# Transposing the layer-normalised activations by SP crossbar DMA instead of TensorE from chunk 1 on

A Trainium2 kernel in raw Bass, reviewed for correctness before it was run.

## The reference

~~~python
import numpy as np
import jax
import jax.numpy as jnp
def _softmax(x, axis=-1):
    return jax.nn.softmax(x, axis=axis)
def _gelu(x):
    return jax.nn.gelu(x, approximate=True)
def _silu(x):
    return jax.nn.silu(x)
def _sigmoid(x):
    return jax.nn.sigmoid(x)
def _layernorm(x, axis=-1, eps=1e-05):
    m = jnp.mean(x, axis=axis, keepdims=True)
    v = jnp.var(x, axis=axis, keepdims=True)
    return (x - m) / jnp.sqrt(v + eps)
def _scatter_add(tgt, idx, src, axis=0):
    return tgt.at[idx].add(src)
def _segment_sum(src, seg, n):
    return jax.ops.segment_sum(src, seg, n)
kernel_name = 'mk_xattn_seq_d1_seqx_r2_0a49e6'
def setup_inputs(seed: int=0):
    np.random.seed(seed)
    _w = jnp.asarray
    def _rec_inputs():
        import jax
        import jax.numpy as jnp
        _rk = jax.random.key(seed)
        x = -0.0005207 + 1.001 * jax.random.normal(jax.random.fold_in(_rk, 1), (8, 1024, 512), jnp.float32)
        _lenS = 1024 - jax.random.randint(jax.random.fold_in(_rk, 7), (8,), 0, max(1, 1024 // 4) + 1, jnp.int32)
        _lenS2 = 64 - jax.random.randint(jax.random.fold_in(_rk, 8), (8,), 0, max(1, 64 // 4) + 1, jnp.int32)
        _ctx_1024P = jax.random.normal(jax.random.fold_in(_rk, 11), (8, 16, 512), jnp.float32)
        _ctx_1024c = jax.random.dirichlet(jax.random.fold_in(_rk, 511), 0.3 * jnp.ones((16,), jnp.float32), (8, 64))
        _ctx_1024t = jnp.einsum('bsk,bkd->bsd', _ctx_1024c, _ctx_1024P)
        _ctx_1024t = _ctx_1024t * jax.lax.rsqrt(jnp.mean(jnp.square(_ctx_1024t)) + 1e-12) * 0.953939
        ctx_1024 = 4.13588e-05 + 0.999923 * (_ctx_1024t + 0.3 * jax.random.normal(jax.random.fold_in(_rk, 611), (8, 64, 512), jnp.float32))
        return (x, ctx_1024)
    x, ctx_1024 = _rec_inputs()
    def _L0_xattn_setup():
        import jax, jax.numpy as jnp
        import numpy as np
        B, S, R, D, H, FF = (2, 512, 4, 512, 16, 2048)
        HD = D // H
        NEG_INF = jnp.float32(-jnp.inf)
        def _layer_norm(x, g, b, eps=1e-05):
            m = jnp.mean(x, axis=-1, keepdims=True)
            v = jnp.mean((x - m) ** 2, axis=-1, keepdims=True)
            return (x - m) * jax.lax.rsqrt(v + eps) * g + b
        def _forward(query, context, wq, wk, wv, bq, bk, bv, wo, bo, ln1_g, ln1_b, ln2_g, ln2_b, w1, b1, w2, b2):
            Bq, Sq, Dm = query.shape
            Sc = context.shape[1]
            hd = Dm // H
            q = _layer_norm(query, ln1_g, ln1_b)
            qh = (q @ wq + bq).reshape(Bq, Sq, H, hd)
            kh = (context @ wk + bk).reshape(Bq, Sc, H, hd)
            vh = (context @ wv + bv).reshape(Bq, Sc, H, hd)
            scale = 1.0 / jnp.sqrt(jnp.float32(hd))
            scores = jnp.einsum('bqhd,bkhd->bhqk', qh, kh) * scale
            pos_in_block = jnp.arange(Sc) % Sq
            allowed = pos_in_block[None, :] <= jnp.arange(Sq)[:, None]
            scores = jnp.where(allowed[None, None, :, :], scores, NEG_INF)
            probs = jax.nn.softmax(scores, axis=-1)
            o = jnp.einsum('bhqk,bkhd->bqhd', probs, vh).reshape(Bq, Sq, Dm)
            attn_out = o @ wo + bo
            x = query + attn_out
            h = _layer_norm(x, ln2_g, ln2_b)
            ff = jax.nn.gelu(h @ w1 + b1, approximate=False) @ w2 + b2
            return x + ff
        key = jax.random.key(seed)
        ks = jax.random.split(key, 10)
        sc = 0.02
        return {'query': jax.random.normal(ks[0], (B, S, D), dtype=jnp.float32), 'context': jax.random.normal(ks[1], (B, S * R, D), dtype=jnp.float32), 'wq': jax.random.normal(ks[2], (D, D), dtype=jnp.float32) * sc, 'wk': jax.random.normal(ks[3], (D, D), dtype=jnp.float32) * sc, 'wv': jax.random.normal(ks[4], (D, D), dtype=jnp.float32) * sc, 'bq': jnp.zeros((D,), jnp.float32), 'bk': jnp.zeros((D,), jnp.float32), 'bv': jnp.zeros((D,), jnp.float32), 'wo': jax.random.normal(ks[5], (D, D), dtype=jnp.float32) * sc, 'bo': jnp.zeros((D,), jnp.float32), 'ln1_g': jnp.ones((D,), jnp.float32), 'ln1_b': jnp.zeros((D,), jnp.float32), 'ln2_g': jnp.ones((D,), jnp.float32), 'ln2_b': jnp.zeros((D,), jnp.float32), 'w1': jax.random.normal(ks[6], (D, FF), dtype=jnp.float32) * sc, 'b1': jnp.zeros((FF,), jnp.float32), 'w2': jax.random.normal(ks[7], (FF, D), dtype=jnp.float32) * sc, 'b2': jnp.zeros((D,), jnp.float32)}
    _L0_xattn_all = _L0_xattn_setup()
    _L0_xattn_in = {k: v for k, v in _L0_xattn_all.items() if k in ('wq', 'wk', 'wv', 'bq', 'bk', 'bv', 'wo', 'bo', 'ln1_g', 'ln1_b', 'ln2_g', 'ln2_b', 'w1', 'b1', 'w2', 'b2')}
    del _L0_xattn_all
    return {'x': x, 'ctx_1024': ctx_1024, 'L0_xattn_wq': _L0_xattn_in['wq'], 'L0_xattn_wk': _L0_xattn_in['wk'], 'L0_xattn_wv': _L0_xattn_in['wv'], 'L0_xattn_bq': _L0_xattn_in['bq'], 'L0_xattn_bk': _L0_xattn_in['bk'], 'L0_xattn_bv': _L0_xattn_in['bv'], 'L0_xattn_wo': _L0_xattn_in['wo'], 'L0_xattn_bo': _L0_xattn_in['bo'], 'L0_xattn_ln1_g': _L0_xattn_in['ln1_g'], 'L0_xattn_ln1_b': _L0_xattn_in['ln1_b'], 'L0_xattn_ln2_g': _L0_xattn_in['ln2_g'], 'L0_xattn_ln2_b': _L0_xattn_in['ln2_b'], 'L0_xattn_w1': _L0_xattn_in['w1'], 'L0_xattn_b1': _L0_xattn_in['b1'], 'L0_xattn_w2': _L0_xattn_in['w2'], 'L0_xattn_b2': _L0_xattn_in['b2']}
def reference(x, ctx_1024, L0_xattn_wq, L0_xattn_wk, L0_xattn_wv, L0_xattn_bq, L0_xattn_bk, L0_xattn_bv, L0_xattn_wo, L0_xattn_bo, L0_xattn_ln1_g, L0_xattn_ln1_b, L0_xattn_ln2_g, L0_xattn_ln2_b, L0_xattn_w1, L0_xattn_b1, L0_xattn_w2, L0_xattn_b2):
    import jax
    import jax.numpy as jnp
    def _L0_xattn_ref(query, context, wq, wk, wv, bq, bk, bv, wo, bo, ln1_g, ln1_b, ln2_g, ln2_b, w1, b1, w2, b2):
        import jax, jax.numpy as jnp
        import numpy as np
        B, S, R, D, H, FF = (2, 512, 4, 512, 16, 2048)
        HD = D // H
        NEG_INF = jnp.float32(-jnp.inf)
        def _layer_norm(x, g, b, eps=1e-05):
            m = jnp.mean(x, axis=-1, keepdims=True)
            v = jnp.mean((x - m) ** 2, axis=-1, keepdims=True)
            return (x - m) * jax.lax.rsqrt(v + eps) * g + b
        def _forward(query, context, wq, wk, wv, bq, bk, bv, wo, bo, ln1_g, ln1_b, ln2_g, ln2_b, w1, b1, w2, b2):
            Bq, Sq, Dm = query.shape
            Sc = context.shape[1]
            hd = Dm // H
            q = _layer_norm(query, ln1_g, ln1_b)
            qh = (q @ wq + bq).reshape(Bq, Sq, H, hd)
            kh = (context @ wk + bk).reshape(Bq, Sc, H, hd)
            vh = (context @ wv + bv).reshape(Bq, Sc, H, hd)
            scale = 1.0 / jnp.sqrt(jnp.float32(hd))
            scores = jnp.einsum('bqhd,bkhd->bhqk', qh, kh) * scale
            pos_in_block = jnp.arange(Sc) % Sq
            allowed = pos_in_block[None, :] <= jnp.arange(Sq)[:, None]
            scores = jnp.where(allowed[None, None, :, :], scores, NEG_INF)
            probs = jax.nn.softmax(scores, axis=-1)
            o = jnp.einsum('bhqk,bkhd->bqhd', probs, vh).reshape(Bq, Sq, Dm)
            attn_out = o @ wo + bo
            x = query + attn_out
            h = _layer_norm(x, ln2_g, ln2_b)
            ff = jax.nn.gelu(h @ w1 + b1, approximate=False) @ w2 + b2
            return x + ff
        return _forward(query, context, wq, wk, wv, bq, bk, bv, wo, bo, ln1_g, ln1_b, ln2_g, ln2_b, w1, b1, w2, b2)
    x = _L0_xattn_ref(x, ctx_1024, L0_xattn_wq, L0_xattn_wk, L0_xattn_wv, L0_xattn_bq, L0_xattn_bk, L0_xattn_bv, L0_xattn_wo, L0_xattn_bo, L0_xattn_ln1_g, L0_xattn_ln1_b, L0_xattn_ln2_g, L0_xattn_ln2_b, L0_xattn_w1, L0_xattn_b1, L0_xattn_w2, L0_xattn_b2)
    return x
_drawn_inputs = setup_inputs
def setup_inputs(seed=0):
    import zlib
    import numpy as np
    out = dict(_drawn_inputs(seed))
    spreads = {'L0_xattn_bq': (0.0, 0.8),
     'L0_xattn_bk': (0.0, 0.8),
     'L0_xattn_bv': (0.0, 0.1),
     'L0_xattn_bo': (0.0, 0.1),
     'L0_xattn_ln1_g': (1.0, 0.6),
     'L0_xattn_ln1_b': (0.0, 0.8),
     'L0_xattn_ln2_g': (1.0, 0.2),
     'L0_xattn_ln2_b': (0.0, 0.342),
     'L0_xattn_b1': (0.0, 0.1),
     'L0_xattn_b2': (0.0, 0.1)}
    factors = {'L0_xattn_wq': 6.651, 'L0_xattn_wk': 6.537}
    for name, (base, spread) in spreads.items():
        noise = np.random.default_rng([zlib.crc32(name.encode()), seed]).standard_normal(out[name].shape)
        drawn = base * np.exp(spread * noise) if base else spread * noise
        out[name] = jnp.asarray(drawn.astype(out[name].dtype))
    for name, factor in factors.items():
        out[name] = (out[name] * factor).astype(out[name].dtype)
    return out
~~~

## The kernel before

This version passed the check below.

Parts that the change does not touch are left out, as marked.

~~~python
from contextlib import ExitStack
import numpy as np
import concourse.bass as bass
from concourse import mybir
F32 = mybir.dt.float32
F16 = mybir.dt.float16
BF16 = mybir.dt.bfloat16
I32 = mybir.dt.int32
ALU = mybir.AluOpType
ACT = mybir.ActivationFunctionType
AX_X = mybir.AxisListType.X
AX_XY = mybir.AxisListType.XY
P = 128
D = 512
KT = D // P
HEADS = 16
HD = D // HEADS
GH = P // HD
BATCH = 8
SQ = 1024
SC = 64
NCTX = BATCH * SC
FF = 2048
NJ = FF // P
CHUNK = 512
TT = CHUNK // P
HALF = CHUNK // 2
NCHUNK = BATCH * SQ // CHUNK
NPAIR = HEADS // 2
EPS = 1e-5
MASKED = -(2.0 ** 120)
TINY = 1e-18
LN_SCALE = 2.0 ** 10
PROB_SCALE = 2.0 ** 14
LN_BOUND = D
LAG = 3
GROUPS = NJ + LAG
PLAN = {
    0: [("T", 0)], 2: [("T", 1)], 4: [("T", 2), ("T", 3)],
    7: [("Q", 0), ("Q", 1), ("Q", 2), ("Q", 3)],
    8: [("S", 0)], 10: [("S", 1)], 11: [("E", 0), ("E", 1)], 12: [("S", 2)],
    13: [("U", 0), ("U", 1)], 14: [("S", 3)],
    15: [("Z", 0), ("Z", 1), ("L", 0), ("L", 1), ("E", 2), ("E", 3)],
    16: [("U", 2), ("U", 3)],
    18: [("Z", 2)], 19: [("Z", 3), ("L", 2), ("L", 3)],
    20: [("V", 0), ("V", 1)], 23: [("V", 2), ("V", 3)],
    25: [("O", 0), ("O", 1), ("O", 2), ("O", 3)],
    27: [("H", 0)], 28: [("H", 1)], 29: [("N", 0), ("N", 1)], 30: [("H", 2)],
    31: [("H", 3), ("N", 2), ("N", 3)], 33: [("A", 0), ("A", 1)],
}
PLAN_FIRST = {
    0: [("Q", 0)], 1: [("Q", 1)], 2: [("Q", 2)], 3: [("Q", 3)],
    4: [("S", 0)], 5: [("W", 2)], 6: [("S", 1), ("E", 0), ("U", 0)], 7: [("W", 3)],
    8: [("S", 2), ("E", 1), ("U", 1)], 9: [("S", 3), ("E", 2), ("U", 2)], 10: [("E", 3), ("U", 3)],
    12: [("Z", 0), ("L", 0)], 13: [("Z", 1), ("L", 1)], 14: [("Z", 2), ("L", 2)], 15: [("Z", 3), ("L", 3)],
    16: [("V", 0), ("V", 1)], 17: [("V", 2), ("V", 3)],
    18: [("O", 0)], 19: [("O", 1)], 20: [("O", 2)], 21: [("O", 3)],
    22: [("H", 0)], 23: [("H", 1)], 24: [("H", 2)], 25: [("H", 3)],
    27: [("N", 0), ("N", 1)], 28: [("N", 2), ("N", 3)], 30: [("A", 0), ("A", 1)],
}
W2_SUMS_AT = (0, 1, 20, 21)
BIAS_ROWS_AT, BIAS_COLUMNS_AT = 0, 2
SCALES_AT = 3
CONV_FROM = 12
W2_SCALES_AT = 26
def wait(eng, sem, value):
    if isinstance(value, int) and value <= 0:
        return
    eng.wait_ge(sem, value)
def cross_attention_block(nc, x, context, wq, wk, wv, bq, bk, bv, wo, bo,
                          ln1_g, ln1_b, ln2_g, ln2_b, w1, b1, w2, b2, out):
    x_tiles = x.rearrange("b (n p) d -> (b n) p d", p=P)
    out_tiles = out.rearrange("b (n p) d -> (b n) p d", p=P)
    ctx_rows = context.rearrange("b s d -> (b s) d").rearrange("(n p) d -> p n d", p=P)
    with ExitStack() as ctx:
        def sb(name, shape, dt):
            return ctx.enter_context(nc.sbuf_tensor(name, shape, dt))
        def sem(name):
            return ctx.enter_context(nc.semaphore(name))
        wq_hi, wq_lo = (sb(n, [P, KT, D], F16) for n in ("wq_hi", "wq_lo"))
        wo_hi, wo_lo = (sb(n, [P, KT, D], F16) for n in ("wo_hi", "wo_lo"))
        PIECE = KT * D
# ... lines 83 to 98 left out
        ARENA = 34 * D
# ... lines 100 to 105 left out
        NG = 4
# ... lines 107 to 112 left out
        pT_blocks = [p.bitcast(F16).rearrange("p (b n) -> p b n", n=P) for p in probs]
        pT = prob_words.bitcast(F16).rearrange("p (t a g n) -> p t a g n", t=TT, a=2, g=NPAIR)
        x1_a = carve(TT * D)
        hT_a = carve(KT * CHUNK)
        gelu_at = used[0]
        gelu_full = [carve(CHUNK) for _ in range(2)]
        g_pair = [carve(CHUNK).bitcast(F16).rearrange("p (a n) -> p a n", a=2) for _ in range(NG)]
        raw2_at = used[0]
        x1_b = carve(TT * D)
        hT_b = carve(KT * CHUNK)
        x1 = [v.rearrange("p (t n) -> p t n", t=TT) for v in (x1_a, x1_b)]
        hT = [v.bitcast(F16).rearrange("p (a k n) -> p a k n", a=2, k=KT) for v in (hT_a, hT_b)]
        def raw(at, n):
            return arena[:, at + n * PIECE:at + (n + 1) * PIECE].rearrange("p (k n) -> p k n", k=KT)
        ctx_raw, wk_raw, wv_raw, wq_raw, wo_raw = (raw(raw_at, n) for n in range(5))
        unused = arena[:, gelu_at + PIECE:gelu_at + PIECE + PIECE // 2].bitcast(BF16)
        w2_raw += [raw(raw2_at, n) for n in range(N2 // 2)]
        x_sb = sb("x_sb", [P, TT, D], F32)
        xhat = sb("xhat", [P, 2, D], F32)
        act_T = sb("act_T", [P, 2, KT, CHUNK], F16)
        aT_hi, aT_lo = act_T[:, 0], act_T[:, 1]
        qT_words = sb("qT", [P, 2 * KT * CHUNK], F16)
        qT = qT_words[:, :].rearrange("p (a k n) -> p a k n", a=2, k=KT)
        phl = qT_words[:, :].rearrange("p (t a n) -> p t a n", t=2, a=2)
        qT_hi, qT_lo = qT[:, 0], qT[:, 1]
        kT_sb = sb("kT_sb", [P, 2, KT, NCTX], F16)
        v_sb = sb("v_sb", [P, 2, BATCH, D], F16)
        bo_row = sb("bo_row", [P, D], F32)
        b2_row = sb("b2_row", [P, D], F32)
        ident = sb("ident", [P, P], F32)
        ident_bf = sb("ident_bf", [P, P], BF16)
        causal = sb("causal", [P, HEADS // 2, SC], BF16)
        mask_k = sb("mask_k", [P, 2], F16)
        mask_v = sb("mask_v", [P, 2 * HD], F16)
        W2_ORDER = (2, 3, 0, 1)
        NV = 6 * KT + NJ
# ... lines 149 to 158 left out
        ROUNDS = (slice(MC, MQ), slice(MQ, MO), slice(MO, M2), slice(M2, M2 + N2))
# ... lines 160 to 178 left out
        ff2_ps = ctx.enter_context(nc.psum_tensor("ff2_ps", [P, TT, D], F32))
        ff1_ps = ctx.enter_context(nc.psum_tensor("ff1_ps", [P, 2, CHUNK], F32))
        at_ps = ctx.enter_context(nc.psum_tensor("at_ps", [P, 2, CHUNK], F32))
# ... lines 182 to 203 left out
        conv_hi = sem("conv_hi")
        conv_lo = sem("conv_lo")
        kv_ps = sem("kv_ps")
        wv_scaled = sem("wv_scaled")
        wv_out = sem("wv_out")
        kv_full_set, kv_hi, kv_out = (sem(n) for n in ("kv_full_set", "kv_hi", "kv_out"))
        v_biased = sem("v_biased")
        v_moved = sem("v_moved")
        x_loaded = [sem(f"x_loaded{t}") for t in range(TT)]
        out_stored = [sem(f"out_stored{t}") for t in range(TT)]
        ln_mv, ln_ve, ln_rstd, ln_out = (sem(n) for n in ("ln_mv", "ln_ve", "ln_rstd", "ln_out"))
        xb_set = sem("xb_set")
        x1b_set = sem("x1b_set")
        blk_set = sem("blk_set")
        (t_ps, q_ps, s_ps, v_ps, o_ps, h_ps, ff1_done, ff2_done) = (sem(n) for n in (
            "t_ps", "q_ps", "s_ps", "v_ps", "o_ps", "h_ps", "ff1_done", "ff2_done"))
        moves_begun = sem("moves_begun")
        z_moved = [sem(f"z_moved{t}") for t in range(TT)]
        t_hi, t_lo, q_out, q_hi, q_lo, s_max, s_sub, e_set, s_sum, s_rec, p_norm = (sem(n) for n in (
            "t_hi", "t_lo", "q_out", "q_hi", "q_lo", "s_max", "s_sub", "e_set", "s_sum", "s_rec", "p_norm"))
        z_hi, z_lo, v_hi, v_lo, x1_set, h_hi, h_lo, g_full, g_hi, g_lo, out_set = (sem(n) for n in (
            "z_hi", "z_lo", "v_hi", "v_lo", "x1_set", "h_hi", "h_lo", "g_full", "g_hi", "g_lo", "out_set"))
        ctxT_banks = [ff2_ps[:, k, :] for k in range(KT)]
        conversions = []
        def convert_pieces(raw_w, scale_at, hi, lo):
            for k in range(KT):
                conversions.append((raw_w[:, k], scale_at(k), hi[:, k], lo[:, k]))
            return len(conversions)
        CONV_K = convert_pieces(wk_raw, lambda k: col(AK), wk_hi, wk_lo)
        CONV_Q = convert_pieces(wq_raw, lambda k: gs1[:, k:k + 1], wq_hi, wq_lo)
        CONV_O = convert_pieces(wo_raw, lambda k: col(AO), wo_hi, wo_lo)
# ... lines 235 to 241 left out
        CONV_FIRST = len(conversions)
# ... lines 243 to 260 left out
        def halves(c, t):
            return ff2_ps[:, 0:2, :] if isinstance(c, int) and c == 0 and t % 2 else at_ps[:, :, :]
        def slots(eng, slot, loads=False):
            slot(0, 0, True, False, 0)
            slot(1, 1, True, True, None)
# ... lines 266 to 274 left out
        def _(sp):
            sp.dma_start(ctx_raw, ctx_rows).then_inc(ctx_loaded, 16)
            sp.dma_start(wk_raw, wk.rearrange("(k p) n -> p k n", p=P)).then_inc(w_loaded[W_K], 16)
            row = 0
            for v in (bq, bk, ln1_g, ln1_b, ln2_g, ln2_b, b1):
                n = v.shape[0] // P
                sp.dma_start(vec_rows[row:row + n, :], v.rearrange("(k p) -> k p", p=P)).then_inc(vecs_loaded, 16)
                row += n
            sp.dma_start(wv_raw, wv.rearrange("(k p) n -> p k n", p=P)).then_inc(w_loaded[W_V], 16)
            sp.dma_start(bv_row, bv.rearrange("(a n) -> a n", a=1).to_broadcast([P, D])).then_inc(bv_loaded, 16)
            sp.dma_start(wq_raw, wq.rearrange("(k p) n -> p k n", p=P)).then_inc(w_loaded[W_Q], 16)
            for t in range(TT):
                sp.dma_start(x_sb[:, t], x_tiles[t]).then_inc(x_loaded[t], 16)
            for v, dst in ((bo, bo_row[:, :]), (b2, b2_row[:, :])):
                sp.dma_start(dst, v.rearrange("(a n) -> a n", a=1).to_broadcast([P, D])).then_inc(rows_loaded, 16)
            sp.dma_start(wo_raw, wo.rearrange("(k p) n -> p k n", p=P)).then_inc(w_loaded[W_O], 16)
            for n in range(N1):
                sp.dma_start(w1_raw[n], w1[:, n * D:(n + 1) * D].rearrange("(k p) n -> p k n", p=P)
# ... lines 293 to 298 left out
            def move_values(n, batches):
                even, odd = slice(batches.start, batches.stop, 2), slice(batches.start + 1, batches.stop, 2)
                sp.wait_ge(kv_out, KT + batches.stop // 2)
                for a in range(2):
                    for half in (slice(0, SC), slice(SC, P)):
                        sp.dma_start(v_sb[half, a, odd, :], v_sb[SC:P, a, even, :]).then_inc(v_moved, 16)
                sp.wait_ge(v_moved, (6 * n + 4) * 16)
                for a in range(2):
                    sp.dma_start(v_sb[SC:P, a, even, :], v_sb[0:SC, a, even, :]).then_inc(v_moved, 16)
            move_values(0, slice(0, 2))
            move_values(1, slice(2, BATCH))
            for n in W2_ORDER[2:]:
                load_w2(n)
            def move_probs(c, t):
                sp.wait_ge(z_lo, 4 * c + t + 1)
                sp.sem_inc(moves_begun, 1)
                sp.dma_start_transpose(pT_blocks[t],
                                       phl[:, t % 2].rearrange("p a n -> p (a n)")).then_inc(z_moved[t], 16)
            def slot(c, par, attn, ff, batch):
                if attn:
                    for t in range(TT):
                        move_probs(c, t)
                if not isinstance(c, int) or c < NCHUNK - 1:
                    for t in range(TT):
                        sp.wait_ge(x1_set, 4 * c + t + 1)
                        sp.dma_start(x_sb[:, t], x_tiles[4 * c + (TT + t)]).then_inc(x_loaded[t], 16)
                if ff:
                    for t in range(TT):
                        sp.wait_ge(out_set, 4 * c + (t + 1 - TT))
                        sp.dma_start(out_tiles[4 * c + (t - TT)], x1[1 - par][:, t]).then_inc(out_stored[t], 16)
            slots(sp, slot, loads=True)
            for t in range(TT):
                sp.wait_ge(out_stored[t], 16 * NCHUNK)
        @block.gpsimd
        def _(pool):
            nc.gpsimd.memset(ident[:, :], 0.0).then_inc(pool_chain, 1)
            nc.gpsimd.memset(causal[:, :, :], 0.0).then_inc(pool_chain, 1)
            pool.wait_ge(pool_chain, 2)
# ... lines 337 to 340 left out
            def reduce_maxima(n):
                if n < len(ROUNDS) - 1:
                    pool.wait_ge(max_ready[n], 1)
                nc.gpsimd.partition_all_reduce(gmax[:, ROUNDS[n]], maxima[:, ROUNDS[n]], P,
# ... lines 345 to 350 left out
            for k in range(KT):
                pool.wait_ge(wv_scaled, k + 1)
                nc.gpsimd.tensor_tensor(wv_lo[:, k], wv_raw[:, k], wv_hi[:, k], ALU.subtract).then_inc(wv_out, 1)
            reduce_maxima(1)
            pool.wait_ge(const_dve, 2)
# ... lines 356 to 367 left out
            for n in range(2):
                values_bias(n)
                values_low(n)
            def slot(c, par, attn, ff, batch):
                first = isinstance(c, int) and c == 0
                def key_blocks():
# ... lines 374 to 385 left out
                def add_bo():
                    for t in range(TT):
                        pool.wait_ge(ln_out, 8 * c + t + 1)
                        nc.gpsimd.tensor_tensor(x_sb[:, t], x_sb[:, t], bo_row[:, :], ALU.add).then_inc(xb_set, 1)
                def normalise(t):
                    pool.wait_ge(s_rec, 4 * c + t + 1)
# ... lines 392 to 394 left out
                def add_b2():
                    pool.wait_ge(ln_out, 8 * c)
                    for t in range(TT):
                        nc.gpsimd.tensor_tensor(x1[1 - par][:, t], x1[1 - par][:, t], b2_row[:, :], ALU.add
# ... lines 399 to 436 left out
        def _(act):
            def convert(n):
                src, scale, hi, lo = conversions[n]
                for piece in range(N2):
                    if n == conv_w2[piece] - KT:
                        act.wait_ge(conv_lo, conv_w1[piece])
                    if n == conv_w1[piece] - KT and piece >= N1 // 2:
                        act.wait_ge(conv_lo, conv_w2[piece - N1 // 2])
                nc.scalar.activation(hi, src, ACT.Copy, scale=scale).then_inc(conv_hi, 1)
            def magnitudes(n, sums_before):
                act.wait_ge(w_loaded[n], 16)
                wait(act, sums_ready, sums_before)
                src, column = (wo_raw, MO) if n == W_O else (w2_raw[n - W_2], M2 + n - W_2)
                nc.scalar.activation(unused, src.rearrange("p k n -> p (k n)"), ACT.Abs,
                                     accum_out=maxima[:, column:column + 1]).then_inc(sums_ready, 1)
            def bias_rows(n, width, into):
                act.wait_ge(bias_rows_ps[n], 1)
                nc.scalar.activation(into, bias_bank[n][:, 0:width], ACT.Copy).then_inc(bias_rows_set[n], 1)
            act.wait_ge(ctxT_ps, 1)
            act.wait_ge(scales_ready[0], 1)
            for k in range(KT):
                nc.scalar.activation(ctxT_hi[:, k], ctxT_banks[k], ACT.Copy, scale=col(AC)).then_inc(ctx_hi, 1)
                convert(k)
            bias_rows(0, P, q_full[0][:, 0:P])
            for k in range(KT):
                nc.scalar.activation(wv_hi[:, k], wv_raw[:, k], ACT.Copy, scale=col(AV))
                nc.scalar.activation(wv_raw[:, k], wv_raw[:, k], ACT.Copy, scale=col(AV)).then_inc(wv_scaled, 1)
            act.wait_ge(kv_scales_ready, 1)
            for m in range(KT):
                act.wait_ge(kv_ps, m + 1)
                if m >= 2:
                    act.wait_ge(kv_out, m - 1)
                for into, done in ((kv_full[m % 2], kv_full_set), (kT_sb[:, 0, m], kv_hi)):
                    nc.scalar.activation(into, ff1_ps[:, m % 2, :], ACT.Identity,
                                         bias=bkp[:, m:m + 1], scale=col(CK)).then_inc(done, 1)
            def step(c, par, kind, t):
                bank = at_ps[:, t % 2, :]
                if kind in "TH":
                    if kind == "H" and t == 0 and isinstance(c, int) and c == 1:
                        act.wait_ge(conv_lo, len(conversions))
                    done, into, hi = (t_ps, t_hi, aT_hi) if kind == "T" else (h_ps, h_hi, hT[par][:, 0])
                    act.wait_ge(done, 4 * c + t + 1)
                    nc.scalar.activation(hi[:, :, t * P:(t + 1) * P], bank.rearrange("p (k n) -> p k n", k=KT),
                                         ACT.Copy).then_inc(into, 1)
                elif kind == "Q":
                    act.wait_ge(q_ps, 4 * c + t + 1)
                    wait(act, q_lo, 4 * c + (t - 1))
                    nc.scalar.activation(q_full[t % 2], bank, ACT.Identity, bias=bqp[:, t:t + 1],
                                         scale=col(CQ)).then_inc(q_out, 1)
                elif kind == "W":
                    values_full(t)
                    values_high(t)
                elif kind == "E":
                    act.wait_ge(s_sub, 4 * c + t + 1)
                    nc.scalar.activation(probs[t], probs[t], ACT.Exp, scale=col(CE)).then_inc(e_set, 1)
                elif kind == "Z":
                    act.wait_ge(p_norm, 4 * c + t + 1)
                    if t < 2:
                        act.wait_ge(s_ps, 4 * c + TT)
                        wait(act, z_moved[t + 2], 16 * c)
                    else:
                        act.wait_ge(z_moved[t - 2], 16 * c + 16)
                    nc.scalar.activation(phl[:, t % 2, 0], probs[t], ACT.Copy, scale=PROB_SCALE).then_inc(z_hi, 1)
                elif kind == "V":
                    act.wait_ge(v_ps, 4 * c + t + 1)
# ... lines 502 to 510 left out
            def values_high(n):
                act.wait_ge(v_biased, n + 1)
                nc.scalar.activation(v_sb[:, 0, 2 * n], kv_full[n % 2], ACT.Copy).then_inc(kv_hi, 1)
            step(0, 0, "T", 0)
            step(0, 0, "T", 1)
# ... lines 516 to 524 left out
            magnitudes(W_O, 0)
            def slot(c, par, attn, ff, batch):
                first = isinstance(c, int) and c == 0
                for g in range(GROUPS):
# ... lines 529 to 532 left out
                    if ff and g < NJ:
                        act.wait_ge(ff1_done, NJ * c + (g + 1 - NJ))
                        if g >= 2:
                            act.wait_ge(g_lo, NJ * c + (g - 1 - NJ))
                        else:
                            wait(act, g_lo, NJ * c + (-NJ))
                        nc.scalar.activation(gelu_full[g % 2], ff1_ps[:, g % 2, :], ACT.Gelu,
                                             bias=b1p[:, g:g + 1], scale=col(C1)).then_inc(g_full, 1)
                    for position in (2 * g, 2 * g + 1):
                        if attn:
                            for kind, t in plan(c, position):
                                step(c, par, kind, t)
                        for n in conversions_at(c, position):
                            convert(n)
                        if first and position in W2_SUMS_AT:
                            n = W2_SUMS_AT.index(position)
                            magnitudes(W_2 + W2_ORDER[n], n + 1)
                if first:
                    act.wait_ge(scales_ready[3], 1)
            slots(act, slot)
        @block.vector
        def _(dve):
            links = [0]
            def link(ins):
                links[0] += 1
                ins.then_inc(chain, 1)
                dve.wait_ge(chain, links[0])
            nc.vector.memset(mask_k[:, :], 0.0).then_inc(chain, 1)
            nc.vector.memset(mask_v[:, :], 0.0).then_inc(chain, 1)
            nc.vector.memset(minus_half[:, :], -0.5).then_inc(chain, 1)
            links[0] += 3
            dve.wait_ge(chain, 3)
# ... lines 565 to 570 left out
            dve.wait_ge(const_set, 1)
            nc.vector.tensor_copy(ident_bf[:, :], ident[:, :]).then_inc(const_dve, 1)
            def norm_stats(c, n, src):
                nc.vector.bn_stats(stats[:, n, :], src)
                nc.vector.drain()
                nc.vector.bn_aggr(mv[:, n, :], stats[:, n, :]).then_inc(ln_mv, 1)
                dve.wait_ge(ln_mv, 8 * c + n + 1)
                nc.vector.tensor_scalar(ve[:, n:n + 1], mv[:, n, 1:2], EPS, LN_SCALE ** -2, ALU.add, ALU.mult
                                        ).then_inc(ln_ve, 1)
            def norm_apply(c, n, src):
                dve.wait_ge(ln_rstd, 8 * c + n + 1)
                k = n % TT
                if n < 2:
                    wait(dve, h_ps, 4 * c + (n - 1))
                elif n < TT:
                    dve.wait_ge(t_ps, 4 * c + (n - 1))
                elif k < 2:
                    dve.wait_ge(t_ps, 4 * c + (k + 3))
                else:
                    dve.wait_ge(h_ps, 4 * c + (k - 1))
                nc.vector.tensor_scalar(xhat[:, k % 2, :], src, mv[:, n, 0:1], rstd[:, n:n + 1],
                                        ALU.subtract, ALU.mult).then_inc(ln_out, 1)
            def low(lo, src, factor, hi, done):
                nc.vector.scalar_tensor_tensor(lo, src, factor, hi, ALU.mult, ALU.subtract).then_inc(done, 1)
            def convert(n):
                src, scale, hi, lo = conversions[n]
                dve.wait_ge(conv_hi, n + 1)
                low(lo, src, scale, hi, conv_lo)
            def absmax(n, src, axis=AX_X, done=None):
                nc.vector.tensor_reduce(maxima[:, n:n + 1], src, axis, ALU.max, apply_absolute_value=True
                                        ).then_inc(done or chain, 1)
                links[0] += done is None
            dve.wait_ge(ctx_loaded, 16)
            absmax(MC, ctx_raw, AX_XY)
            dve.wait_ge(w_loaded[W_K], 16)
# ... lines 606 to 615 left out
            absmax(MBV, bv_row, done=max_ready[0])
            def bounds(first, last=None):
                return bound[:, first:(first if last is None else last) + 1]
            def a(first, last=None):
                return power[:, first:(first if last is None else last) + 1]
            def r(first, last=None):
                return inverse[:, first:(first if last is None else last) + 1]
            def gm(first, last=None):
                return gmax[:, first:(first if last is None else last) + 1]
            def sc(first, last=None):
                return scales[:, first:(first if last is None else last) + 1]
            def times(out, *terms):
# ... lines 628 to 630 left out
                else:
                    link(nc.vector.tensor_scalar(out, src, rest[0], rest[1], ALU.mult, ALU.mult))
            def powers(first, last):
                link(nc.vector.tensor_scalar(a(first, last).bitcast(I32), bounds(first, last).bitcast(I32),
                                             0x7F800000, None, ALU.bitwise_and))
# ... lines 636 to 659 left out
            def first_stats(t):
                dve.wait_ge(x_loaded[t], 16)
                norm_stats(0, t, x_sb[:, t])
            def query_scales():
# ... lines 664 to 741 left out
            def slot(c, par, attn, ff, batch):
                last = isinstance(c, int) and c == NCHUNK - 1
                def step(kind, t):
# ... lines 745 to 754 left out
                    elif kind == "Q":
                        dve.wait_ge(q_out, 4 * c + t + 1)
                        nc.vector.tensor_copy(qT_hi[:, t], q_full[t % 2]).then_inc(q_hi, 1)
                        dve.wait_ge(q_hi, 4 * c + t + 1)
                        nc.vector.tensor_tensor(qT_lo[:, t], q_full[t % 2], qT_hi[:, t], ALU.subtract).then_inc(q_lo, 1)
                    elif kind == "S":
                        dve.wait_ge(s_ps, 4 * c + t + 1)
                        scores = halves(c, t).rearrange("p a (h k) -> p (a h) k", k=SC)
                        nc.vector.tensor_reduce(smax[:, t, :], scores, AX_X, ALU.max).then_inc(s_max, 1)
                        dve.wait_ge(s_max, 4 * c + t + 1)
                        nc.vector.tensor_tensor(probs[t].rearrange("p (h k) -> p h k", k=SC), scores,
                                                smax[:, t, :].unsqueeze(2).to_broadcast([P, HEADS, SC]),
                                                ALU.subtract).then_inc(s_sub, 1)
                    elif kind == "N" and not last:
                        dve.wait_ge(x_loaded[t], 16 * (c + 2))
                        norm_stats(c + 1, t, x_sb[:, t])
                    elif kind == "A" and not last:
                        norm_apply(c + 1, t, x_sb[:, t])
                    elif kind == "U":
                        dve.wait_ge(e_set, 4 * c + t + 1)
                        nc.vector.reduce_sum(ssum[:, t, :], probs[t].rearrange("p (h k) -> p h k", k=SC), AX_X
                                             ).then_inc(s_sum, 1)
                        dve.wait_ge(s_sum, 4 * c + t + 1)
                        nc.vector.reciprocal(rsum[:, t, :], ssum[:, t, :]).then_inc(s_rec, 1)
                    elif kind == "L":
                        dve.wait_ge(z_hi, 4 * c + t + 1)
                        low(phl[:, t % 2, 1], probs[t], PROB_SCALE, phl[:, t % 2, 0], z_lo)
                    elif kind == "V":
                        dve.wait_ge(v_hi, 4 * c + t + 1)
                        cut = (slice(None), slice(2 * (t % 2), 2 * (t % 2) + 2),
                               slice((t // 2) * HALF, (t // 2 + 1) * HALF))
                        low(aT_lo[cut], bank.rearrange("p (m n) -> p m n", m=2), 1.0 / PROB_SCALE, aT_hi[cut], v_lo)
                    elif kind == "O":
                        dve.wait_ge(o_ps, 4 * c + t + 1)
                        dve.wait_ge(xb_set, 4 * c + t + 1)
                        wait(dve, out_stored[t], 16 * c + (-16))
                        nc.vector.scalar_tensor_tensor(x1[par][:, t], bank, col(CO), x_sb[:, t],
                                                       ALU.mult, ALU.add).then_inc(x1_set, 1)
                        dve.wait_ge(x1_set, 4 * c + t + 1)
                        norm_stats(c, TT + t, x1[par][:, t])
                        if t in (1, 2):
                            norm_apply(c, TT + t - 1, x1[par][:, t - 1])
                for g in range(GROUPS):
                    if attn:
                        for kind, t in plan(c, 2 * g):
                            step(kind, t)
                    aside(c, 2 * g)
                    if ff and g < NJ:
                        dve.wait_ge(g_full, NJ * c + (g + 1 - NJ))
                        pair = g_pair[g % NG]
                        nc.vector.tensor_scalar(pair[:, 0, :], gelu_full[g % 2], col(SG), None, ALU.mult
                                                ).then_inc(g_hi, 1)
                        dve.wait_ge(g_hi, NJ * c + (g + 1 - NJ))
                        low(pair[:, 1, :], gelu_full[g % 2], col(SG), pair[:, 0, :], g_lo)
                    if attn:
                        for kind, t in plan(c, 2 * g + 1):
                            step(kind, t)
# ... lines 812 to 822 left out
        def _(pe):
# ... lines 824 to 864 left out
            def T_step(c, t):
                pe.wait_ge(ln_out, 8 * c + t + 1)
                if t < 2:
                    wait(pe, h_lo, 4 * c + (t - 1))
                else:
                    pe.wait_ge(t_lo, 4 * c + (t - 1))
                transposes(xhat[:, t % 2, :], at_ps[:, t % 2, :], t_ps)
            pe.wait_ge(ctx_lo, KT)
            pe.wait_ge(conv_lo, CONV_K)
            for m in range(KT):
                if m >= 2:
# ... lines 876 to 892 left out
            for t in range(2, TT):
                values(t - 2)
                T_step(0, t)
            pe.wait_ge(conv_lo, CONV_Q)
            pe.wait_ge(const_set, 2)
            pe.wait_ge(const_dve, 3)
            def slot(c, par, attn, ff, batch):
                def step(kind, t):
                    bank = at_ps[:, t % 2, :]
                    rows = slice(t * P, (t + 1) * P)
                    if kind == "T":
                        T_step(c, t)
                    elif kind == "W":
                        values(t)
                    elif kind == "Q":
                        if t == 0:
                            pe.wait_ge(t_lo, 4 * c + 4)
                        elif t >= 2:
                            pe.wait_ge(q_out, 4 * c + (t - 1))
                        triple(bank, [((wq_hi[:, k, rows], wq_lo[:, k, rows]), (aT_hi[:, k], aT_lo[:, k]))
                                      for k in range(KT)]).then_inc(q_ps, 1)
                    elif kind == "S":
                        if t == 0:
                            pe.wait_ge(q_lo, 4 * c + 4)
                            if batch is not None:
                                pe.wait_ge(blk_set, 4 * batch + 2)
                        elif isinstance(c, int) and c == 0:
                            wait(pe, s_sub, t - 1)
                        else:
                            pe.wait_ge(s_sub, 4 * c + t)
                        masked = batch is not None and t == 0
                        if masked:
                            for e in range(2):
# ... lines 926 to 955 left out
                    elif kind == "O":
                        if t == 0:
                            if isinstance(c, int) and c == 0:
                                pe.wait_ge(conv_lo, CONV_O)
                            pe.wait_ge(v_lo, 4 * c + 4)
                        elif t >= 2:
                            pe.wait_ge(x1_set, 4 * c + (t - 1))
                        triple(bank, [((aT_hi[:, k, rows], aT_lo[:, k, rows]), (wo_hi[:, k], wo_lo[:, k]))
                                      for k in range(KT)]).then_inc(o_ps, 1)
                    elif kind == "H":
                        pe.wait_ge(ln_out, 8 * c + (TT + t + 1))
                        if t < 2:
                            pe.wait_ge(x1_set, 4 * c + (t + 3))
                        else:
                            pe.wait_ge(h_lo, 4 * c + (t - 1))
                        transposes(xhat[:, t % 2, :], bank, h_ps)
                old = hT[1 - par]
                for g in range(GROUPS):
                    if isinstance(c, int) and c == 0 and 2 * g == BIAS_ROWS_AT:
                        for n in range(N1):
                            pe.wait_ge(w_loaded[W_1 + n], 16)
                        pe.wait_ge(kv_full_set, KT + 2)
                        bias_rows(1, B2LN, lambda k, m: w1_raw[m][:, k])
                    if isinstance(c, int) and c == 0 and 2 * g == BIAS_COLUMNS_AT:
                        bias_columns(1, D, bias_rows_sb)
                    if ff and g < NJ:
                        if g % KT == 0 and isinstance(c, int) and c == 1:
                            pe.wait_ge(conv_lo, conv_w1[g // KT])
                        if g == 0:
                            pe.wait_ge(h_lo, 4 * c)
                        if g >= 2:
                            pe.wait_ge(g_full, NJ * c + (g - 1 - NJ))
                        else:
                            wait(pe, g_full, NJ * c + (-NJ))
                        cut = slice(g % KT * P, (g % KT + 1) * P)
                        w1_hi, w1_lo = (w1_pairs[:, g // KT, a] for a in range(2))
                        triple(ff1_ps[:, g % 2, :], [((w1_hi[:, k, cut], w1_lo[:, k, cut]), (old[:, 0, k], old[:, 1, k]))
                                                     for k in range(KT)]).then_inc(ff1_done, 1)
                    if attn:
                        for kind, t in plan(c, 2 * g):
                            step(kind, t)
                    if ff and g >= LAG:
                        j = g - LAG
                        pe.wait_ge(g_lo, NJ * c + (j + 1 - NJ))
                        if j == 0:
                            wait(pe, out_set, 4 * c + (-TT))
                        if isinstance(c, int) and c == 1:
                            pe.wait_ge(conv_lo, conv_w2[j // KT] - KT + j % KT + 1)
                        pair = g_pair[j % NG]
                        for t in range(TT):
# ... lines 1006 to 1015 left out
INPUTS = ["x", "ctx_1024"] + ["L0_xattn_" + n for n in (
    "wq", "wk", "wv", "bq", "bk", "bv", "wo", "bo", "ln1_g", "ln1_b", "ln2_g", "ln2_b", "w1", "b1", "w2", "b2")]
def kernel(**inputs):
# ... lines 1019 to 1022 left out
    for name in INPUTS:
        a = np.ascontiguousarray(inputs[name])
        arrays[f"in_{name}"] = a
        args.append(nc.dram_tensor(f"in_{name}", a.shape, mybir.dt.from_np(a.dtype), kind="ExternalInput").ap())
    out = nc.dram_tensor("out_x", (BATCH, SQ, D), F32, kind="ExternalOutput").ap()
# ... lines 1028 to 1031 left out
~~~

## The change

From chunk 1 on, both layer-norm outputs are split into fp16 high and low halves while tokens are still on partitions. ScalarE writes the high half and VectorE the low half into a new buffer, `norm_hl`. The SP queue then transposes each 128-token tile straight into `act_T` or `hT`. This takes the `T` and `H` transposes and their PSUM evacuations off TensorE and the `at_ps` banks. Chunk 0 keeps the old route, and the next chunk's first norm now finishes inside the current slot.

~~~diff
--- before.py
+++ after.py
@@ -35,19 +35,19 @@
 LN_BOUND = D
 LAG = 3
 GROUPS = NJ + LAG
 PLAN = {
-    0: [("T", 0)], 2: [("T", 1)], 4: [("T", 2), ("T", 3)],
     7: [("Q", 0), ("Q", 1), ("Q", 2), ("Q", 3)],
     8: [("S", 0)], 10: [("S", 1)], 11: [("E", 0), ("E", 1)], 12: [("S", 2)],
     13: [("U", 0), ("U", 1)], 14: [("S", 3)],
     15: [("Z", 0), ("Z", 1), ("L", 0), ("L", 1), ("E", 2), ("E", 3)],
     16: [("U", 2), ("U", 3)],
     18: [("Z", 2)], 19: [("Z", 3), ("L", 2), ("L", 3)],
     20: [("V", 0), ("V", 1)], 23: [("V", 2), ("V", 3)],
-    25: [("O", 0), ("O", 1), ("O", 2), ("O", 3)],
-    27: [("H", 0)], 28: [("H", 1)], 29: [("N", 0), ("N", 1)], 30: [("H", 2)],
-    31: [("H", 3), ("N", 2), ("N", 3)], 33: [("A", 0), ("A", 1)],
+    25: [("O", 0), ("O", 1), ("G", 0), ("O", 2), ("G", 1), ("D", 0), ("O", 3), ("G", 2), ("D", 1),
+         ("G", 3), ("D", 2), ("D", 3)],
+    27: [("N", 0), ("N", 1), ("N", 2), ("N", 3)],
+    29: [("A", 0), ("A", 1), ("C", 0), ("A", 2)], 30: [("C", 1), ("A", 3), ("C", 2)], 31: [("C", 3)],
 }
 PLAN_FIRST = {
     0: [("Q", 0)], 1: [("Q", 1)], 2: [("Q", 2)], 3: [("Q", 3)],
     4: [("S", 0)], 5: [("W", 2)], 6: [("S", 1), ("E", 0), ("U", 0)], 7: [("W", 3)],
@@ -55,9 +55,10 @@
     12: [("Z", 0), ("L", 0)], 13: [("Z", 1), ("L", 1)], 14: [("Z", 2), ("L", 2)], 15: [("Z", 3), ("L", 3)],
     16: [("V", 0), ("V", 1)], 17: [("V", 2), ("V", 3)],
     18: [("O", 0)], 19: [("O", 1)], 20: [("O", 2)], 21: [("O", 3)],
     22: [("H", 0)], 23: [("H", 1)], 24: [("H", 2)], 25: [("H", 3)],
-    27: [("N", 0), ("N", 1)], 28: [("N", 2), ("N", 3)], 30: [("A", 0), ("A", 1)],
+    27: [("N", 0), ("N", 1)], 28: [("N", 2), ("N", 3)],
+    29: [("A", 0), ("A", 1), ("C", 0), ("A", 2)], 30: [("C", 1), ("A", 3), ("C", 2)], 31: [("C", 3)],
 }
 W2_SUMS_AT = (0, 1, 20, 21)
 BIAS_ROWS_AT, BIAS_COLUMNS_AT = 0, 2
 SCALES_AT = 3
@@ -128,8 +129,9 @@
         unused = arena[:, gelu_at + PIECE:gelu_at + PIECE + PIECE // 2].bitcast(BF16)
         w2_raw += [raw(raw2_at, n) for n in range(N2 // 2)]
         x_sb = sb("x_sb", [P, TT, D], F32)
         xhat = sb("xhat", [P, 2, D], F32)
+        norm_hl = sb("norm_hl", [P, TT, 2, D], F16)
         act_T = sb("act_T", [P, 2, KT, CHUNK], F16)
         aT_hi, aT_lo = act_T[:, 0], act_T[:, 1]
         qT_words = sb("qT", [P, 2 * KT * CHUNK], F16)
         qT = qT_words[:, :].rearrange("p (a k n) -> p a k n", a=2, k=KT)
@@ -218,8 +220,11 @@
         (t_ps, q_ps, s_ps, v_ps, o_ps, h_ps, ff1_done, ff2_done) = (sem(n) for n in (
             "t_ps", "q_ps", "s_ps", "v_ps", "o_ps", "h_ps", "ff1_done", "ff2_done"))
         moves_begun = sem("moves_begun")
         z_moved = [sem(f"z_moved{t}") for t in range(TT)]
+        n_hi, n_lo = sem("n_hi"), sem("n_lo")
+        q_moved = [sem(f"q_moved{t}") for t in range(TT)]
+        h_moved = [sem(f"h_moved{t}") for t in range(TT)]
         t_hi, t_lo, q_out, q_hi, q_lo, s_max, s_sub, e_set, s_sum, s_rec, p_norm = (sem(n) for n in (
             "t_hi", "t_lo", "q_out", "q_hi", "q_lo", "s_max", "s_sub", "e_set", "s_sum", "s_rec", "p_norm"))
         z_hi, z_lo, v_hi, v_lo, x1_set, h_hi, h_lo, g_full, g_hi, g_lo, out_set = (sem(n) for n in (
             "z_hi", "z_lo", "v_hi", "v_lo", "x1_set", "h_hi", "h_lo", "g_full", "g_hi", "g_lo", "out_set"))
@@ -313,16 +318,35 @@
                 sp.wait_ge(z_lo, 4 * c + t + 1)
                 sp.sem_inc(moves_begun, 1)
                 sp.dma_start_transpose(pT_blocks[t],
                                        phl[:, t % 2].rearrange("p a n -> p (a n)")).then_inc(z_moved[t], 16)
+            def load_x(c, t):
+                sp.wait_ge(x1_set, 4 * c + t + 1)
+                sp.dma_start(x_sb[:, t], x_tiles[4 * c + (TT + t)]).then_inc(x_loaded[t], 16)
+            def move_norm(c, n, into, moved):
+                t = n % TT
+                sp.wait_ge(n_lo, 8 * c + (n - 7))
+                sp.dma_start_transpose(into[:, :, :, t * P:(t + 1) * P].rearrange("p a k n -> p (a k) n"),
+                                       norm_hl[:, t].rearrange("p a n -> p (a n)")).then_inc(moved[t], 16)
             def slot(c, par, attn, ff, batch):
+                first = isinstance(c, int) and c == 0
+                loads = attn and not (isinstance(c, int) and c == NCHUNK - 1)
                 if attn:
                     for t in range(TT):
                         move_probs(c, t)
-                if not isinstance(c, int) or c < NCHUNK - 1:
+                    if isinstance(c, int) and c == 1:
+                        sp.wait_ge(conv_lo, len(conversions))
                     for t in range(TT):
-                        sp.wait_ge(x1_set, 4 * c + t + 1)
-                        sp.dma_start(x_sb[:, t], x_tiles[4 * c + (TT + t)]).then_inc(x_loaded[t], 16)
+                        if loads:
+                            load_x(c, t)
+                        if t and not first:
+                            move_norm(c, TT + t - 1, hT[par], h_moved)
+                    if not first:
+                        move_norm(c, TT + 3, hT[par], h_moved)
+                if loads:
+                    sp.wait_ge(o_ps, 4 * c + TT)
+                    for t in range(TT):
+                        move_norm(c + 1, t, act_T, q_moved)
                 if ff:
                     for t in range(TT):
                         sp.wait_ge(out_set, 4 * c + (t + 1 - TT))
                         sp.dma_start(out_tiles[4 * c + (t - TT)], x1[1 - par][:, t]).then_inc(out_stored[t], 16)
@@ -471,14 +495,19 @@
                                          bias=bkp[:, m:m + 1], scale=col(CK)).then_inc(done, 1)
             def step(c, par, kind, t):
                 bank = at_ps[:, t % 2, :]
                 if kind in "TH":
-                    if kind == "H" and t == 0 and isinstance(c, int) and c == 1:
-                        act.wait_ge(conv_lo, len(conversions))
                     done, into, hi = (t_ps, t_hi, aT_hi) if kind == "T" else (h_ps, h_hi, hT[par][:, 0])
                     act.wait_ge(done, 4 * c + t + 1)
                     nc.scalar.activation(hi[:, :, t * P:(t + 1) * P], bank.rearrange("p (k n) -> p k n", k=KT),
                                          ACT.Copy).then_inc(into, 1)
+                elif kind in "GA":
+                    ahead, n = (0, TT + t) if kind == "G" else (1, t)
+                    if ahead and isinstance(c, int) and c == NCHUNK - 1:
+                        return
+                    act.wait_ge(ln_out, 8 * c + (8 * ahead + n + 1))
+                    wait(act, q_moved[t] if kind == "G" else h_moved[t], 16 * c)
+                    nc.scalar.activation(norm_hl[:, t, 0], xhat[:, t % 2], ACT.Copy).then_inc(n_hi, 1)
                 elif kind == "Q":
                     act.wait_ge(q_ps, 4 * c + t + 1)
                     wait(act, q_lo, 4 * c + (t - 1))
                     nc.scalar.activation(q_full[t % 2], bank, ACT.Identity, bias=bqp[:, t:t + 1],
@@ -548,9 +577,9 @@
                             n = W2_SUMS_AT.index(position)
                             magnitudes(W_2 + W2_ORDER[n], n + 1)
                 if first:
                     act.wait_ge(scales_ready[3], 1)
-            slots(act, slot)
+            slots(act, slot, loads=True)
         @block.vector
         def _(dve):
             links = [0]
             def link(ins):
@@ -579,18 +608,22 @@
                                         ).then_inc(ln_ve, 1)
             def norm_apply(c, n, src):
                 dve.wait_ge(ln_rstd, 8 * c + n + 1)
                 k = n % TT
-                if n < 2:
-                    wait(dve, h_ps, 4 * c + (n - 1))
-                elif n < TT:
-                    dve.wait_ge(t_ps, 4 * c + (n - 1))
-                elif k < 2:
-                    dve.wait_ge(t_ps, 4 * c + (k + 3))
-                else:
-                    dve.wait_ge(h_ps, 4 * c + (k - 1))
+                if isinstance(c, int) and c == 0:
+                    if n >= TT + 2:
+                        dve.wait_ge(h_ps, k - 1)
+                    elif n >= 2:
+                        dve.wait_ge(t_ps, n - 1)
+                elif isinstance(c, int) and c == 1 and n < 2:
+                    dve.wait_ge(h_ps, n + 3)
                 nc.vector.tensor_scalar(xhat[:, k % 2, :], src, mv[:, n, 0:1], rstd[:, n:n + 1],
                                         ALU.subtract, ALU.mult).then_inc(ln_out, 1)
+            def norm_low(c, n):
+                t = n % TT
+                dve.wait_ge(n_hi, 8 * c + (n - 7))
+                nc.vector.tensor_tensor(norm_hl[:, t, 1], xhat[:, t % 2], norm_hl[:, t, 0], ALU.subtract
+                                        ).then_inc(n_lo, 1)
             def low(lo, src, factor, hi, done):
                 nc.vector.scalar_tensor_tensor(lo, src, factor, hi, ALU.mult, ALU.subtract).then_inc(done, 1)
             def convert(n):
                 src, scale, hi, lo = conversions[n]
@@ -769,8 +802,14 @@
                         dve.wait_ge(x_loaded[t], 16 * (c + 2))
                         norm_stats(c + 1, t, x_sb[:, t])
                     elif kind == "A" and not last:
                         norm_apply(c + 1, t, x_sb[:, t])
+                    elif kind == "C" and not last:
+                        norm_low(c + 1, t)
+                    elif kind == "G":
+                        norm_apply(c, TT + t, x1[par][:, t])
+                    elif kind == "D":
+                        norm_low(c, TT + t)
                     elif kind == "U":
                         dve.wait_ge(e_set, 4 * c + t + 1)
                         nc.vector.reduce_sum(ssum[:, t, :], probs[t].rearrange("p (h k) -> p h k", k=SC), AX_X
                                              ).then_inc(s_sum, 1)
@@ -791,9 +830,9 @@
                         nc.vector.scalar_tensor_tensor(x1[par][:, t], bank, col(CO), x_sb[:, t],
                                                        ALU.mult, ALU.add).then_inc(x1_set, 1)
                         dve.wait_ge(x1_set, 4 * c + t + 1)
                         norm_stats(c, TT + t, x1[par][:, t])
-                        if t in (1, 2):
+                        if isinstance(c, int) and c == 0 and t in (1, 2):
                             norm_apply(c, TT + t - 1, x1[par][:, t - 1])
                 for g in range(GROUPS):
                     if attn:
                         for kind, t in plan(c, 2 * g):
@@ -904,10 +943,13 @@
                         T_step(c, t)
                     elif kind == "W":
                         values(t)
                     elif kind == "Q":
-                        if t == 0:
-                            pe.wait_ge(t_lo, 4 * c + 4)
+                        if t == 0 and isinstance(c, int) and c == 0:
+                            pe.wait_ge(t_lo, 4)
+                        elif t == 0:
+                            for n in range(TT):
+                                pe.wait_ge(q_moved[n], 16 * c)
                         elif t >= 2:
                             pe.wait_ge(q_out, 4 * c + (t - 1))
                         triple(bank, [((wq_hi[:, k, rows], wq_lo[:, k, rows]), (aT_hi[:, k], aT_lo[:, k]))
                                       for k in range(KT)]).then_inc(q_ps, 1)
@@ -980,10 +1022,13 @@
                         bias_columns(1, D, bias_rows_sb)
                     if ff and g < NJ:
                         if g % KT == 0 and isinstance(c, int) and c == 1:
                             pe.wait_ge(conv_lo, conv_w1[g // KT])
-                        if g == 0:
-                            pe.wait_ge(h_lo, 4 * c)
+                        if g == 0 and isinstance(c, int) and c == 1:
+                            pe.wait_ge(h_lo, 4)
+                        elif g == 0:
+                            for n in range(TT):
+                                pe.wait_ge(h_moved[n], 16 * c + (-16))
                         if g >= 2:
                             pe.wait_ge(g_full, NJ * c + (g - 1 - NJ))
                         else:
                             wait(pe, g_full, NJ * c + (-NJ))
~~~

## The check

The check is the build for the chip, then a run in the instruction-level simulator with its race detector on. The run must end, and the outputs must be finite and agree with the reference within bounds. The ways it can end:

A. it passes
B. a data race: two accesses to the same memory (SBUF, PSUM or DRAM) that nothing orders, a PSUM bank conflict among them
C. a semaphore race: a wait that different increments can meet, or an increment or clear that is not ordered with a wait and can change what the wait sees
D. deadlock or hang: instructions wait on each other for ever, whether the build finds the cycle, the simulator stops, or the run times out
E. NaN or inf turns up in an output or on the way
F. wrong values: finite, but they differ from the reference by more than the check allows
G. a read of memory that was never written or still holds another tile's data, or an access out of bounds
H. the build refuses the kernel: no space, an operand or instruction that the hardware rules do not allow, or a check of the builder such as low-precision accumulation
I. the chip stops the program with an error

## The review, before the run

**Counts.** `n_hi` and `n_lo` start in slot 0 with the four `A`/`C` steps for chunk 1.
- The wait is `8 * c + (n - 7)`. It gives 1..4 for chunk 1's query norm, 5..8 for its `G`/`D` steps and 9 for chunk 2's first, which matches the increments.
- `q_moved[t]` reaches 16(c+1) in slot c. TensorE's `Q` and ScalarE's `G` wait for 16c.
- `h_moved[t]` reaches 16c in slot c. `A` waits for 16c, and FF1 in the next slot waits for `16 * c + (-16)`. Slot 16 therefore waits for 240, and chunks 1..15 supply 240.
- `ln_out` still runs n = 0..7 per chunk, so the pool's `8 * c + t + 1` and `8 * c` waits still hold.
- ScalarE now uses `loads=True`, as SP does, so the last chunk appears to have an integer `c` and its `A` returns early. VectorE skips `N`, `A` and `C` there through `last`.

**xhat, two slots.** The order is `G0 O2 G1 D0 O3 G2 D1 G3 D2 D3`. `D0` waits for ScalarE's read through `n_hi`, and `G2` follows `D0` on VectorE. `A0 A1 C0 A2 C1 A3 C2 C3` works the same way. At the change from chunk 0, `dve.wait_ge(h_ps, n + 3)` covers the TensorE readers of `H` 2 and 3.

**norm_hl.** ScalarE waits for the previous DMA read of slot t (`q_moved` before `G`, `h_moved` before `A`). VectorE's low write follows `n_hi`, so it inherits that order. SP waits for `n_lo`, which implies both halves are written.

**act_T.** SP waits for `o_ps` at 4c+4 before the query moves, so all `Q` and `O` reads are finished. Chunk c+1's `V` writes come after `Q`, which waited for all four moves.

**hT.** In slot c the DMA writes `hT[par]`, last read by FF1 in slot c-1. The path is FF1, then `o_ps`, then VectorE `O`, then `n_lo`, then SP. In slot 1, `hT_b` still overlaps staged w2. The guard moved from ScalarE to SP as `sp.wait_ge(conv_lo, len(conversions))`. The old `H` wait at position 27 implies the conversions end by 26. The next consumer of SP, `N` at 27, therefore cannot close a cycle.

**at_ps.** `Q` no longer waits for `t_lo` after chunk 0. SP passes `x1_set` for all four tiles before the query moves. TensorE also waits for a `g_lo` issued after VectorE's last `O` read. For chunk 1, `h_lo` precedes `n_lo` on VectorE. No unordered bank reuse is left.

**Deadlock.** ScalarE blocks at 25 on VectorE's `G` steps. VectorE's `D` steps need only earlier `G` steps on ScalarE. ScalarE's `A` needs `h_moved`, which SP issues after position 25 alone. SP issues the query moves before it waits for `out_set`. No cycle found.

**Transposes.** All are issued from SP, so the single-stream rule in the Trainium skill's "DMA: Bandwidth & Descriptors" holds. The input is [128, 1024] fp16, and the output is 8 blocks of 128 with stride 512. Block `(a k)` at partition p gets feature 128k+p of half a, which is the layout the matmuls read. The strided destination differs from the contiguous `pT_blocks`, and every offset is a multiple of 256 bytes.

**Numerics.** The hi/lo split is the same as before, only ahead of the transpose. With `LN_SCALE` 1024 and D = 512 the bound is about 23170, inside fp16.

**Least trust: SBUF space.** `norm_hl` adds 8 KiB per partition. The arena is 68 KiB, the two FF weight pairs need 64, and the other visible tensors about 74. That is 206 KiB before the change, without the small vectors. The skill's "SBUF — State Buffer" page gives 224 KiB active and about 208 usable with the default descriptor scratch. Small vectors of about 2 KiB would already bring the earlier, passing kernel to about 208. This kernel shows no GpSimd DMA, so a smaller scratch is plausible. The total after the change is then about 216 KiB, which fits but is tight.

Chances: A 67, B 7, C 2, D 6, E 1, F 3, G 1, H 12, I 1.

Forecast: A.

## The result

The version failed with a data race.

~~~text
RaceCondition: Single-core race (core 0)
WRITE(xhat) without proper synchronization with prior op READ(xhat) which is DVE instruction #179, but this WRITE is only synchronized with DVE instructions through #177.
Prior Instruction I-2208 : DVE TensorTensor wait:S[n_hi]>=1 out=[dt.float16@norm_hl_set+512:[[4096, 128], [1, 512]]] in=[dt.float32@xhat_set:[[1024, 128], [1, 512]], dt.float16@norm_hl_set:[[4096, 128], [1, 512]]] op=AluOpType.subtract  update:S[n_lo]++1
Current Instruction I-2210 : DVE TensorScalarPtr wait:S[ln_rstd]>=11 out=[dt.float32@xhat_set:[[1024, 128], [1, 512]]] in=[dt.float32@x_sb_set+1024:[[2048, 128], [1, 512]], dt.float32@mv_set+4:[[16, 128], [1, 1]], dt.float32@rstd_set+2:[[8, 128], [1, 1]]] op0=AluOpType.subtract reverse0=False op1=AluOpType.mult reverse1=False apply_transpose=False is_tensor_scalar_addr=False is_scalar_tensor_tensor=False is_tensor_tensor_scan=False negate_second_output=False  update:S[ln_out]++1
~~~

## The repair

A later version passed the same check. Against the failing version:

~~~diff
--- before.py
+++ after.py
@@ -319,18 +319,19 @@
                 sp.sem_inc(moves_begun, 1)
                 sp.dma_start_transpose(pT_blocks[t],
                                        phl[:, t % 2].rearrange("p a n -> p (a n)")).then_inc(z_moved[t], 16)
             def load_x(c, t):
                 sp.wait_ge(x1_set, 4 * c + t + 1)
                 sp.dma_start(x_sb[:, t], x_tiles[4 * c + (TT + t)]).then_inc(x_loaded[t], 16)
             def move_norm(c, n, into, moved):
                 t = n % TT
                 sp.wait_ge(n_lo, 8 * c + (n - 7))
+                sp.sem_inc(moves_begun, 1)
                 sp.dma_start_transpose(into[:, :, :, t * P:(t + 1) * P].rearrange("p a k n -> p (a k) n"),
                                        norm_hl[:, t].rearrange("p a n -> p (a n)")).then_inc(moved[t], 16)
             def slot(c, par, attn, ff, batch):
                 first = isinstance(c, int) and c == 0
                 loads = attn and not (isinstance(c, int) and c == NCHUNK - 1)
                 if attn:
                     for t in range(TT):
                         move_probs(c, t)
                     if isinstance(c, int) and c == 1:
@@ -610,18 +611,20 @@
                 dve.wait_ge(ln_rstd, 8 * c + n + 1)
                 k = n % TT
                 if isinstance(c, int) and c == 0:
                     if n >= TT + 2:
                         dve.wait_ge(h_ps, k - 1)
                     elif n >= 2:
                         dve.wait_ge(t_ps, n - 1)
                 elif isinstance(c, int) and c == 1 and n < 2:
                     dve.wait_ge(h_ps, n + 3)
+                else:
+                    dve.wait_ge(n_lo, 8 * c + (n - 9))
                 nc.vector.tensor_scalar(xhat[:, k % 2, :], src, mv[:, n, 0:1], rstd[:, n:n + 1],
                                         ALU.subtract, ALU.mult).then_inc(ln_out, 1)
             def norm_low(c, n):
                 t = n % TT
                 dve.wait_ge(n_hi, 8 * c + (n - 7))
                 nc.vector.tensor_tensor(norm_hl[:, t, 1], xhat[:, t % 2], norm_hl[:, t, 0], ALU.subtract
                                         ).then_inc(n_lo, 1)
             def low(lo, src, factor, hi, done):
                 nc.vector.scalar_tensor_tensor(lo, src, factor, hi, ALU.mult, ALU.subtract).then_inc(done, 1)
~~~

## Which parts matter

Each of these was run through the same check:

- only the part of the repair at lines 328 to 328 (from `sp.dma_start_transpose(into[:, :, :, t * P:(t + 1) * P].rearrange("p a`) of the failing version: failed with a data race, as before
- only the part of the repair at lines 619 to 619 (from `nc.vector.tensor_scalar(xhat[:, k % 2, :], src, mv[:, n, 0:1], rstd[:,`) of the failing version: passed the check

## Why

`xhat` has two slots, chosen by `k % 2` in `norm_apply` and `t % 2` in `norm_low`. Before the change TensorE read it, and VectorE waited on `t_ps` or `h_ps` before each overwrite where one was needed. From chunk 1 on, ScalarE reads a slot for the high half and VectorE itself reads it for the low half.

The new `norm_apply` keeps waits for chunk 0 and for `c == 1 and n < 2`. For every other call its only wait is `dve.wait_ge(ln_rstd, 8 * c + n + 1)`, which for the reported write says nothing about the last readers of its `xhat` slot.

The message can be counted out. The prior instruction waits for `n_hi` at 1. In `norm_low` the wait is `8 * c + (n - 7)`, so c = 1 and n = 0: this is `C 0` in slot 0, reading `xhat` slot 0. The current instruction waits for `ln_rstd` at 11. With `8 * c + n + 1` and n below 8, that is c = 1 and n = 2: `A 2`, writing `xhat` slot 0.

`PLAN_FIRST` has them adjacent at position 29: `("A", 0), ("A", 1), ("C", 0), ("A", 2)`. So VectorE issues the overwrite directly after its own read, with no wait between them for that read's completion.

The limit at #177 fits this order. `C 0` waits for ScalarE's `n_hi`, and ScalarE had waited for the `ln_out` of `A 0`. That chain proves `A 0` finished, but neither `A 1` nor `C 0`. Numbering these three #177, #178 and #179 is an inference that matches the message.

By the same reading `C 1` before `A 3`, and `D 1` before `G 3`, also lack a wait. `D 0` and `G 2` have `O 3` between them, whose `x1_set` wait and drain come after `D 0`. The message names one pair, so the other pairs are not shown by any run.

The repair adds `dve.wait_ge(n_lo, 8 * c + (n - 9))` in an `else` branch. The low half of tile n - 2, which last read the same slot, makes increment number 8c + (n - 2) - 7 = 8c + n - 9 of `n_lo`. For the reported write that is 8 + 2 - 9 = 1, the increment attached to `C 0`. At a chunk boundary, c = 2 and n = 0 gives 7, the increment of `norm_low(1, 6)`.

The branch therefore covers every overwrite from chunk 1 on whose previous reader was a low-half subtract. The increment comes from an earlier VectorE instruction, so the wait does not add a cycle. It orders the write after completion of the read, so it is a real ordering rather than a way to quiet the checker.

The runs of parts decide between the two edits. The wait in `norm_apply` alone passed. The line `sp.sem_inc(moves_begun, 1)` alone failed with a data race as before, so it neither mends this fault nor is needed to mend it. Who reads `moves_begun` is not in the printed code, and what that increment serves is not settled.

## On a chip

Nothing shown settles harm on a chip. The Trainium skill's "VectorE: DVE Perf Modes" measures stale data for a same-engine read after write, while this is a write after a read; its DRAIN sketch has the first operation's last input consumed before the next one issues, though the page also says an operation that is not held starts earlier. The run shows only that the simulator's detector finds no ordering.

## The review in hindsight

The review stood at the right place and closed it wrongly: "`D0` waits for ScalarE's read through `n_hi`, and `G2` follows `D0` on VectorE. `A0 A1 C0 A2 C1 A3 C2 C3` works the same way." It took issue order on VectorE as completion order. The `n_hi` wait settles ScalarE's read, but the review named no wait for VectorE's own read in `norm_low`.

The printed code hinted that issue order on VectorE is not enough. `link` waits on `chain` after each instruction, `norm_stats` puts `nc.vector.drain()` between two VectorE instructions, and step `S` waits for `s_max` before using its own result. All three are reads after writes, and the printed code does not settle a write after a read: on ScalarE the version that passed overwrites `wv_raw[:, k]` right after reading it into `wv_hi[:, k]`, with no wait between. Asking which semaphore wait stands between `C 0` and `A 2` finds only `ln_rstd`, whose value 11 belongs to the statistics of `N 2`, issued before the read.

"Works the same way" also hid a difference. `D 0` and `G 2` have `O 3` between them, with a VectorE completion wait, while `C 0` and `A 2` are neighbours. B received 7, and least trust went to SBUF space, although the version built and reached the race detector.

## What to carry to other kernels

When a buffer's reader moves from another engine to the engine that also overwrites it, the old cross-engine wait cannot simply be deleted: ask which wait or explicit drain orders the overwrite after the completion of that engine's own read. For each slot that is used again, name the semaphore increment that follows each of its readers and find the wait for it ahead of the next write, or, for the writing engine's own reads, an explicit drain. In this kernel, program order on VectorE did not satisfy this check, and two instructions next to each other in a schedule are the first pair to test.
